# A change to a kernel

A Trainium2 kernel in Tile. Each change is traced through the code before it is run; then its result is given, and at the end why.

## The inputs

The reference program's inputs, by name, type and shape:

~~~text
x: float32 [4, 512, 512]
ctx_2048: float32 [4, 512, 512]
g_xattn: float32 [2]
g_ffn: float32 [2]
L0_xattn_w: float32 [512]
L0_xattn_u: float32 [512]
L0_ffn_w1: float32 [2048, 512]
L0_ffn_w2: float32 [2048, 512]
L0_ffn_w3: float32 [512, 2048]
L1_xattn_wq: float32 [512, 512]
L1_xattn_bq: float32 [512]
L1_xattn_wkv: float32 [1024, 512]
L1_xattn_bkv: float32 [1024]
L1_xattn_wp: float32 [512, 512]
L1_xattn_bp: float32 [512]
L1_ffn_gamma: float32 [512]
L1_ffn_W: float32 [512, 512]
~~~

## The kernel

This version passes the check below. Parts that the changes do not touch are left out, as marked.

~~~python
import math
from itertools import groupby
from contextlib import ExitStack
import concourse.bass as bass
import concourse.tile as tile
from concourse import mybir
from concourse.masks import make_identity
from concourse._compat import with_exitstack
F32 = mybir.dt.float32
F32R = mybir.dt.float32r
BF16 = mybir.dt.bfloat16
I8 = mybir.dt.int8
# ... lines 13 to 16 left out
PSUM = bass.MemoryType.PSUM
DRAM = bass.MemoryType.DRAM
P = 128
# ... lines 20 to 24 left out
def kernel_body(
    ctx: ExitStack,
# ... lines 27 to 42 left out
    gamma: bass.AP,
    wf: bass.AP,
    out: bass.AP,
):
    nc = tc.nc
    NB, T, D = x.shape
    FF = w1.shape[0]
    NT, NC, NF = T // P, D // P, FF // D
    NH, DH = 16, 32
    NP = NH // 2
    QSCALE = 1.0 / math.sqrt(DH)
    GS = 64
    ROWS = 3
    NG = D // GS
# ... lines 57 to 63 stand in the diff
    dr = ctx.enter_context(tc.tile_pool(name="scratch", bufs=1, space=DRAM))
    ident = cp.tile([P, P], F32, name="ident")
    make_identity(nc, ident)
    identb = cp.tile([P, P], BF16, name="identb")
    nc.vector.tensor_copy(identb, ident)
    ones = cp.tile([P, P], F32, name="ones")
    nc.gpsimd.memset(ones, 1.0)
    comb = cp.tile([P, 2, DH], F32, name="comb")
    for i in range(2):
        nc.vector.tensor_tensor(
            comb[:, i, :],
            ident[:, 2 * DH * i : 2 * DH * i + DH],
            ident[:, 2 * DH * i + DH : 2 * DH * (i + 1)],
            ALU.add,
# ... lines 78 to 91 left out
    gamma_b = cp.tile([P, D], F32, name="gamma_b")
    sq = cp.tile([P, NC], F32, name="sq")
    swp_b = cp.tile([P, D], F32, name="swp_b")
    coef = cp.tile([P, 4], F32, name="coef")
    wD = [[dr.tile([P, NC, D], F32, name=f"wD{m}_{f}") for f in range(NF)] for m in range(3)]
    cD = [dr.tile([P, NC, T], F32, name=f"cD{b}") for b in range(NB)]
    kD = [[dr.tile([2, P, T], F32, name=f"kD{b}_{g}") for g in range(NC)] for b in range(NB)]
    vD = [dr.tile([P, NT, D], F32, name=f"vD{b}") for b in range(NB)]
    qD = [[dr.tile([2, P, T], F32, name=f"qD{b}_{g}") for g in range(NC)] for b in range(NB)]
    def psum_tile(name, tag, dtype=F32):
        pool, bufs = psum["now"]
        return pool.tile([P, D], dtype, name=name, tag=tag, bufs=bufs[tag])
    def bank(name, dtype=F32):
        return psum_tile(name, "m", dtype)
# ... lines 106 to 114 left out
    def in_turn(ins):
        if "on" in turn:
            if "ahead" in turn:
                behind(ins, turn["ahead"])
            turn["last"] = ins
        return ins
    def next_turn():
        if "last" in turn:
            turn["ahead"] = turn["last"]
    def matmul(*args, **kwargs):
        return in_turn(nc.tensor.matmul(*args, **kwargs))
    def transpose(*args):
        return in_turn(nc.tensor.transpose(*args))
    def blocks(a):
        return a.rearrange("p (c q) -> p c q", q=P)
    def bcast(row):
        return row.unsqueeze(0).to_broadcast([P, row.shape[0]])
    def columns(row):
        return row.rearrange("(c p) -> p c", p=P)
    def rsqrt(v, n):
# ... lines 135 to 137 left out
        nc.vector.tensor_scalar(
            y.bitcast(I32), half, -1.0, float(0x5F3759DF), ALU.mult, ALU.add
        )
        for _ in range(3):
# ... lines 142 to 145 left out
            nc.vector.scalar_tensor_tensor(y2, t, 1.5, y, ALU.add, ALU.mult)
            y = y2
        return y
    def layernorm(xb, rms=False, tiles=range(NT), pinned=False):
        n = len(tiles)
        mv = sm.tile([P, n, 2], F32, name="mv", tag="mv")
        for i, t in enumerate(tiles):
# ... lines 153 to 158 left out
        if rms:
            nc.vector.tensor_scalar(v, mv[:, :, 1], LN_EPS, RMS_EPS, ALU.add, ALU.mult)
            nc.vector.tensor_tensor(v, v, mv[:, :, 1], ALU.add)
        else:
            nc.vector.tensor_scalar(v, mv[:, :, 1], LN_EPS, None, ALU.add)
        y = rsqrt(v, n)
        r = sm.tile([P, 2, n], F32, name="ln_r", tag="ln_r", bufs=6)
        nc.vector.tensor_copy(r[:, 0, :], y)
        nc.vector.scalar_tensor_tensor(r[:, 1, :], mv[:, :, 0], -1.0, y, ALU.mult, ALU.mult)
        return {t: (r[:, 0, i : i + 1], r[:, 1, i : i + 1]) for i, t in enumerate(tiles)}
    def centred(dst, xb, r, t):
        nc.scalar.activation(dst, xb[:, t, :], AF.Identity, bias=r[t][1], scale=r[t][0])
    def centred_aside(dst, xb, r, t):
        nc.gpsimd.tensor_scalar(dst, xb[:, t, :], r[t][0], r[t][1], ALU.mult, ALU.add)
    def absmax(dst, src):
        nc.vector.tensor_reduce(dst, src, AX.X, ALU.max, apply_absolute_value=True)
    def quantise(dst, src, rscale, lo, hi=127.0):
        nc.vector.tensor_scalar(src, src, rscale, hi, ALU.mult, ALU.min)
        nc.vector.tensor_scalar(src, src, lo, MAGIC, ALU.max, ALU.add)
        nc.vector.tensor_scalar(dst, src, MAGIC, None, ALU.subtract)
    def int8_scale(s, r, amax):
        nc.vector.tensor_scalar(s, amax, 1.0 / 127.0, 1e-8, ALU.mult, ALU.max)
        nc.vector.reciprocal(r, s)
    def rounded(src, r):
        nc.scalar.activation(src, src, AF.Identity, bias=magic[:, 0:1], scale=r)
    def transposed_rows(dst, src):
        pt = bank("qr_ps")
        for c in range(NC):
            transpose(pt[:, c * P : (c + 1) * P], src[:, c * P : (c + 1) * P], ident)
        nc.scalar.activation(dst, blocks(pt), AF.Identity, bias=magic[:, 1:2])
# ... lines 189 to 195 stand in the diff
                went = next(chain, None) is not None or went
                next_turn()
            if went:
                yield
    def split(half, src, bias):
        nc.scalar.activation(half[:, 0, :], src, AF.Identity, bias=bias)
        nc.vector.scalar_tensor_tensor(
            half[:, 1, :], src, bias, half[:, 0, :].bitcast(F32), ALU.add, ALU.subtract
        )
    def vectors():
        for i, g in enumerate((g_xattn, g_ffn)):
            nc.sync.dma_start(out=gates[:, 2 * i : 2 * i + 2], in_=bcast(g))
        nc.scalar.activation(gates, gates, AF.Tanh)
# ... lines 209 to 215 left out
    class Weights:
        def __init__(self, pool):
            self.pool = pool
            self.raw, self.sign, self.wT, self.ints = {}, {}, {}, {}
            self.asum = cp.tile([P, 3, NF, NC], F32, name="asum")
            self.sp = cp.tile([P, NC], F32, name="sp")
        def load(self, key, src):
            wn = self.pool.tile([P, NC, D], F32, name="wn", tag="wn", bufs=2)
            nc.sync.dma_start(out=wn, in_=src.rearrange("(j p) c -> p j c", p=P))
            self.raw[key] = wn
        def transposed(self, src, dst, alternate):
            for c in range(NC):
                pt = bank("wt_ps", BF16)
                for j in range(NC):
                    transpose(
                        pt[:, j * P : (j + 1) * P], src[:, j, c * P : (c + 1) * P], identb
                    )
                if (c + alternate) % 2:
                    nc.scalar.copy(dst(c), pt)
                else:
                    nc.vector.tensor_copy(dst(c), pt)
# ... lines 237 to 248 left out
        def signs(self, m, f, sums=True):
            sg = self.pool.tile([P, NC, D], BF16, name="sg", tag="sg", bufs=2)
# ... lines 251 to 256 left out
        def turned(self, m, f):
            wT = ring.tile([P, NC, D], F32R, name="wT", tag="w")
            self.transposed(self.sign.pop((m, f)), lambda c: wT[:, c, :], m + f)
            nc.sync.dma_start(out=wD[m][f], in_=wT.bitcast(F32))
            self.wT[m, f] = wT
# ... lines 262 to 267 left out
        def mean(self, m):
            s = sm.tile([P, 1], F32, name="asum1", tag="asum1")
            nc.vector.tensor_reduce(
                s, self.asum[:, m].rearrange("p f j -> p (f j)"), AX.X, ALU.add
            )
            return self.mean_abs(s, FF * D)
        def up_scales(self):
            nc.vector.tensor_scalar(coef[:, 0:1], self.mean(0), 0.5, None, ALU.mult)
            nc.vector.tensor_tensor(coef[:, 1:2], coef[:, 0:1], self.mean(1), ALU.mult)
        def down_scale(self):
            nc.vector.tensor_tensor(coef[:, 2:3], self.mean(2), gates[:, 2:3], ALU.mult)
        def rounded(self, key):
# ... lines 280 to 282 left out
            s = sq if key == "q" else self.sp
            r = sm.tile([P, NC], F32, name="w_r", tag="w_r")
            int8_scale(s, r, am)
            wi = self.pool.tile([P, NC, D], BF16, name="wi", tag="sg", bufs=2)
# ... lines 287 to 291 left out
        def ternary_sums(self):
            wn = self.raw["f"]
            part = sm.tile([P, GS], F32, name="w_part", tag="w_part", bufs=1)
            self.fsum = fsum = cp.tile([P, 1], F32, name="fsum")
            pieces = wn.rearrange("p j c -> p (j c)").rearrange("p (a c) -> p a c", a=GS)
            nc.vector.tensor_reduce(part, pieces, AX.X, ALU.add, apply_absolute_value=True)
            nc.vector.tensor_reduce(fsum, part, AX.X, ALU.add)
        def ternary(self):
            wn = self.raw.pop("f")
            mf = self.mean_abs(self.fsum, D * D)
            nc.vector.tensor_scalar(mf, mf, 1e-5, None, ALU.add)
            nc.vector.tensor_scalar(
                coef[:, 3:4], mf, gates[:, 3:4], 1.0 / 127.0, ALU.mult, ALU.mult
# ... lines 305 to 307 left out
            wi = self.pool.tile([P, NC, D], BF16, name="wi", tag="sg", bufs=2)
            for j in range(NC):
                quantise(wi[:, j, :], wn[:, j, :], rf, -1.0, 1.0)
            self.ints["f"] = wi
        def ints_turned(self, key):
            dst = {"q": wqT, "p": wpT, "f": wfT}[key]
            self.transposed(self.ints.pop(key), lambda c: dst[:, c, :], 0)
        def output_scales(self):
            pb = bank("pb_ps")
            for j in range(NC):
                full = self.pool.tile([P, P], F32, name="w_full", tag="w_full")
                nc.vector.tensor_copy(full, self.sp[:, j : j + 1].to_broadcast([P, P]))
                transpose(pb[:, j * P : (j + 1) * P], full, ident)
# ... lines 321 to 332 stand in the diff
        def transposed(self, dst, src):
            pt = bank("ct_ps")
            for c in range(NC):
                transpose(pt[:, c * P : (c + 1) * P], src[:, c * P : (c + 1) * P], ident)
            nc.scalar.copy(dst, blocks(pt))
        def fetch(self, b):
            if b < 2:
                cn = [
                    ff.tile([P, 2, D], F32, name="cn", tag=("xp", "hr")[b], bufs=3 - b)
                    for _ in range(2)
                ]
            else:
                whole = self.pool.tile([P, NC, D], F32, name="cn", tag="wn", bufs=2)
# ... lines 346 to 350 left out
        def load(self, b):
            if b == 1:
                cT = self.second
            else:
                cT = self.pool.tile([P, NC, T], F32, name=f"cT{b}", tag="cT")
            self.cT[b] = cT
            for t in range(NT):
# ... lines 358 to 361 left out
        def weights(self, i):
            wn = ring.tile([P, NC, D], F32, name="wkv_n", tag="w")
            half = wkv[i * D : (i + 1) * D, :]
            nc.sync.dma_start(out=wn, in_=half.rearrange("(j p) c -> p j c", p=P))
            self.raw.append(wn)
            if i:
                return
            with nc.allow_non_contiguous_dma(reason="a short vector, once"):
                nc.sync.dma_start(out=self.bkc, in_=columns(bkv[0:D]))
            nc.sync.dma_start(out=self.bv_b, in_=bcast(bkv[D : 2 * D]))
        def weights_turned(self, i):
            wn = self.raw[i]
            for j in range(NC):
                at = i * D + j * P
                self.transposed(self.wkvT[:, :, at : at + P], wn[:, j, :])
        def keys_values(self, b, tag):
            cT = self.cT[b]
            for g in range(NC):
                kp = psum_tile("k_ps", tag)
# ... lines 381 to 388 left out
                half = self.pool.tile([P, 2, T], F32R, name="k_half", tag="k_half", bufs=2)
                split(half, kp, self.bkc[:, g : g + 1])
                nc.sync.dma_start(
                    out=kD[b][g].rearrange("i p t -> p i t"), in_=half.bitcast(F32)
                )
                yield
            for t in range(NT):
                vp = psum_tile("v_ps", tag)
                for c in range(NC):
                    matmul(
                        vp,
                        lhsT=cT[:, c, t * P : (t + 1) * P],
                        rhs=self.wkvT[:, c, D : 2 * D],
# ... lines 402 to 408 stand in the diff
    def load_batch(b):
        xb = st.tile([P, NT, D], F32, name=f"xb{b}", tag="xb")
        rows = x[b].rearrange("(t p) d -> p t d", p=P)
        if b:
            nc.sync.dma_start(out=xb, in_=rows)
        else:
            for t in range(NT):
                nc.sync.dma_start(out=xb[:, t, :], in_=rows[:, t, :])
        return xb
    def wkv_layer(b, xb):
        kT = wk.tile([P, NC, T], F32, name=f"wk_k{b}", tag="wk_k")
# ... lines 420 to 423 left out
        for t in range(NT):
            xn = wk.tile([P, D], F32, name="wk_xn", tag="wk_v")
            centred(xn, xb, r, t)
            yield
            pt = bank("wk_ps")
            for c in range(NC):
                transpose(pt[:, c * P : (c + 1) * P], xn[:, c * P : (c + 1) * P], ident)
            nc.scalar.copy(kT[:, :, t * P : (t + 1) * P], blocks(pt))
        def chunk(c):
            def row(name):
                if b == 0 and c % 2:
                    return ff.tile([P, T + 1], F32, name=name, tag="ff_a", bufs=3)
                return wk.tile([P, T + 1], F32, name=name, tag=name)
            if b < 2:
                v = context.cT[b][:, c, :]
            else:
                v = wk.tile([P, T], F32, name="wk_v", tag="wk_v")
# ... lines 441 to 445 left out
            nc.vector.tensor_tensor_scan(
                o[:, 1:], w_c.to_broadcast([P, T]), k, NEG_INF, ALU.add, ALU.max
            )
            if b == 0:
                e = ring.tile([P, 4, T], F32, name="wk_e", tag="w")
            else:
                e = wk.tile([P, 4, T], F32, name="wk_e", tag="wk_e")
            z = row("wk_p")[:, 0:T]
            nc.gpsimd.tensor_tensor(z, k, o[:, 0:T], ALU.subtract)
            for i, (sign, at) in enumerate(((1.0, u_c), (-1.0, w_c), (-1.0, u_n), (1.0, w_n))):
                nc.scalar.activation(e[:, i, :], z, AF.Relu, bias=at, scale=sign)
            nc.scalar.activation(e, e, AF.Exp, scale=-1.0)
            yield True
            A, E2, E, A2 = (e[:, i, :] for i in range(4))
            q = row("wk_q")
            p = row("wk_p")
            nc.gpsimd.memset(q[:, 0:1], 0.0)
# ... lines 463 to 488 stand in the diff
        s = sm.tile([P, NG], F32, name="qg_s", tag="qg_s")
        absmax(s, grouped(src))
        nc.vector.tensor_scalar(s, s, 1e-5, 1.0 / 127.0, ALU.max, ALU.mult)
        r = sm.tile([P, NG], F32, name="qg_r", tag="qg_r")
        nc.vector.reciprocal(r, s)
        qi = ff.tile([P, D], I8, name="qg_i", tag="qg_i", bufs=1)
        nc.vector.tensor_tensor(
            grouped(qi), grouped(src), r.unsqueeze(2).to_broadcast([P, NG, GS]), ALU.mult
        )
        qb = ff.tile([P, D], BF16, name="qg_b", tag="qg_b", bufs=1)
# ... lines 499 to 503 left out
    def parts(src, tag, bufs, pool=None):
        pt = bank("tp_ps")
        for c in range(NC):
            transpose(pt[:, c * P : (c + 1) * P], src[:, c * P : (c + 1) * P], ident)
        part = (pool or ff).tile([P, 2, D], F32R, name=tag, tag=tag, bufs=bufs)
        nc.scalar.copy(part[:, 0, :], pt)
        nc.vector.tensor_tensor(
            part[:, 1, :], pt, part[:, 0, :].bitcast(F32), ALU.subtract
        )
        return part
    def ffn_layer(xb, made=None):
        r = layernorm(xb)
        xparts, wT, hparts, acc, hidden = {}, {}, {}, {}, {}
        size = NT if made else NT // 2
        def inputs(t):
            xn = ff.tile([P, D], F32, name="ff_xn", tag="ff_a", bufs=3)
            centred(xn, xb, r, t)
            hidden[t] = quantised(xn)
        def inputs_parts(t):
            last = t == 3 and made
            xparts[t] = parts(hidden.pop(t), "xp", 1 if last else 3, made.pool if last else None)
        def weights(m, f):
            if made:
                wT[m, f] = made.wT.pop((m, f))
            else:
                wT[m, f] = ring.tile([P, NC, D], F32R, name="wT", tag="w")
                nc.sync.dma_start(out=wT[m, f].bitcast(F32), in_=wD[m][f])
        def up(t, f, i):
            hp = psum_tile("ff_hp", "hp")
            part = xparts[t]
            for c in range(NC):
                for n in range(2):
                    matmul(
                        hp,
                        lhsT=part[:, n, c * P : (c + 1) * P],
                        rhs=wT[i, f][:, c, :],
                        start=(c == 0 and n == 0),
# ... lines 541 to 551 stand in the diff
        def down(t, f):
            if f == 0:
                acc[t] = psum_tile("ff_acc", "acc")
            part = hparts.pop((t, f))
            for c in range(NC):
                for n in range(2):
                    matmul(
                        acc[t],
                        lhsT=part[:, n, c * P : (c + 1) * P],
                        rhs=wT[2, f][:, c, :],
                        start=(f == 0 and c == 0 and n == 0),
                        stop=(f == NF - 1 and c == NC - 1 and n == 1),
                    )
            if f == NF - 1:
                xt = xb[:, t, :]
                nc.vector.scalar_tensor_tensor(
                    xt, acc.pop(t), coef[:, 2:3], xt, ALU.mult, ALU.add
                )
        units = [
            (size * k + i, f) for k in range(NT // size) for f in range(NF) for i in range(size)
        ]
        for t in range(size):
            if t == 3:
                inputs_parts(0)
                yield
            inputs(t)
            yield
        for t in range(1 if size > 3 else 0, size):
            inputs_parts(t)
# ... lines 581 to 616 stand in the diff
        alone = b == NB - 1
        if b not in whole:
            whole[b] = (
                pool.tile([P, NC, T], BF16, name="at_xqT", tag="at_xqT", bufs=1),
                pool.tile([P, T], F32, name="at_sxb", tag="at_sxb", bufs=1),
                pool.tile([P, NT, D], F32, name="at_o", tag="at_o", bufs=1),
            )
        xqT, sxb, o_all = whole[b]
        def row(name, dtype=F32):
            return pool.tile([P, D], dtype, name=name, tag="at_row", bufs=ROWS)
        def prepared(t, r):
# ... lines 628 to 633 stand in the diff
            full = row("at_full")[:, 0:P]
            nc.gpsimd.tensor_scalar(full, ones, s[:, 0:1], None, ALU.mult)
            yield True
            transposed_rows(xqT[:, :, t * P : (t + 1) * P], xn)
            sp = bank("sx_ps")[:, 0:P]
            transpose(sp, full, ident)
            nc.scalar.copy(sxb[:, t * P : (t + 1) * P], sp)
            nc.gpsimd.tensor_tensor(xb[:, t, :], xb[:, t, :], bp_b, ALU.add)
            yield True
        for t in tiles[::2]:
            r = layernorm(xb, tiles=range(t, t + 2))
            yield from in_steps([prepared(t, r), prepared(t + 1, r)], 1)
        qR, kR, V, PT, sums, made, lanes, out_s = {}, {}, {}, {}, {}, {}, {}, {}
        def rows(a):
            return slice(DH * a, DH * (a + 1))
        def project(g):
# ... lines 650 to 665 left out
            nc.vector.scalar_tensor_tensor(
                half[1], q, bias, half[0].bitcast(F32), ALU.add, ALU.subtract
# ... lines 668 to 670 left out
        def stack(dst, src, order):
            for a, i in enumerate(order):
# ... lines 673 to 678 left out
        def fetch_keys(p):
            kR[p] = pool.tile([P, 2, T], F32R, name="at_kR", tag="at_kR")
            stack(kR[p], kD[b][p // 2][:, pair(p), :], (0, 1, 0, 1))
        def fetch_queries(k):
            p, h = units[k]
            qR[k] = pool.tile([P, 2, 2 * P], F32R, name="at_qR", tag="at_qR", bufs=3)
            at = lo + 2 * P * h
            stack(qR[k], qD[b][p // 2][:, pair(p), at : at + 2 * P], (0, 0, 1, 1))
        def fetch_values(g):
            V[g] = pool.tile([P, NT, P], F32, name="at_V", tag="at_V")
            nc.sync.dma_start(out=V[g], in_=vD[b][:, :, g * P : (g + 1) * P])
        units = [(p, h) for p in range(NP) for h in range(len(tiles) // 2)]
        def scores(k, i, t):
            p, h = units[k]
# ... lines 693 to 699 stand in the diff
            nm = sm.tile([P, 1], F32, name="at_nm", tag="at_nm", bufs=8)
            nc.vector.tensor_reduce(nm, sp, AX.X, ALU.max, negate=True)
            lanes[k, i, t] = pool.tile([P, T], F32, name="at_P", tag="at_P", bufs=6)
            nc.scalar.activation(
                lanes[k, i, t],
                sp,
                AF.Exp,
                bias=nm,
                accum_out=sums[k][:, t, i : i + 1],
# ... lines 709 to 715 stand in the diff
                transpose(pt[:, m * P : (m + 1) * P], w[:, m * P : (m + 1) * P], ident)
            dst = PT[k][:, i, :, t * P : (t + 1) * P]
            if alone and i:
                made[k] = nc.vector.tensor_copy(dst, blocks(pt))
            else:
                made[k] = nc.scalar.copy(dst, blocks(pt))
        def values(k):
            p, h = units[k]
            acc = bank("o_ps")[:, 0 : 2 * P]
            for m in range(2):
                for i in range(2):
                    for a in range(2):
                        mm = matmul(
                            acc[rows(2 * i + a), :],
                            lhsT=V[p // 2][:, 2 * a + m, rows(2 * (p % 2) + i)],
                            rhs=PT[k][:, i, 2 * a + m, :],
                            start=(m == 0),
                            stop=(m == 1),
                        )
                        behind(mm, made[k])
            del PT[k]
            out_s[k] = pool.tile([P, 2 * P], F32, name="at_os", tag="at_os", bufs=1)
            nc.scalar.copy(out_s[k], acc)
        def collect(k):
            p, h = units[k]
            os = out_s.pop(k)
            pt = bank("ot_ps")[:, 0:P]
            for t in range(2):
                matmul(
                    pt[:, t * 64 : (t + 1) * 64],
                    lhsT=os[:, t * P : (t + 1) * P],
                    rhs=comb.rearrange("p i d -> p (i d)"),
                    start=True,
                    stop=True,
                )
            rt = sm.tile([P, 2, 2], F32, name="at_rt", tag="at_rt")
            nc.vector.reciprocal(rt, sums.pop(k))
            at = tiles[0] + 2 * h
            nc.vector.tensor_tensor(
                o_all[:, at : at + 2, p * 64 : p * 64 + 64].rearrange(
                    "p t (i d) -> p t i d", d=DH
                ),
                pt.rearrange("p (t i d) -> p t i d", i=2, d=DH),
                rt.unsqueeze(3).to_broadcast([P, 2, 2, DH]),
                ALU.mult,
            )
        project(0)
        fetch_keys(0)
        fetch_values(0)
        fetch_queries(0)
        yield
        project(1)
        fetch_queries(1)
# ... lines 769 to 799 stand in the diff
        def project_out(t):
            s = sm.tile([P, 2], F32, name="at_s", tag="at_s")
            o = o_all[:, t, :]
            absmax(s[:, 0:1], o)
            int8_scale(s[:, 0:1], s[:, 1:2], s[:, 0:1])
            rounded(o, s[:, 1:2])
            yield True
            oqT = pool.tile([P, NC, P], BF16, name="at_oqT", tag="at_oqT")
            transposed_rows(oqT, o)
            yield True
            pp = bank("p_ps")
            for c in range(NC):
                matmul(
                    pp, lhsT=oqT[:, c, :], rhs=wpT[:, c, :], start=(c == 0), stop=(c == NC - 1)
                )
            y = row("at_y")
            nc.vector.scalar_tensor_tensor(y, pp, s[:, 0:1], swp_b, ALU.mult, ALU.mult)
# ... lines 817 to 826 stand in the diff
        if r is None:
            r = layernorm(xb, rms=True, tiles=[t])
        xn = pool.tile([P, D], F32, name="tf_xn", tag="at_row", bufs=ROWS)
# ... lines 830 to 835 stand in the diff
        nc.vector.tensor_scalar(s[:, 1:2], s[:, 1:2], 127.0, None, ALU.mult)
        nc.vector.tensor_tensor(s[:, 2:3], s[:, 0:1], coef[:, 3:4], ALU.mult)
        rounded(xn, s[:, 1:2])
        yield True
        xT = pool.tile([P, NC, P], BF16, name="tf_xT", tag="at_oqT")
        transposed_rows(xT, xn)
        yield True
        fp = bank("f_ps")
        for c in range(NC):
            matmul(fp, lhsT=xT[:, c, :], rhs=wfT[:, c, :], start=(c == 0), stop=(c == NC - 1))
        xt = xb[:, t, :]
        nc.vector.scalar_tensor_tensor(xt, fp, s[:, 2:3], xt, ALU.mult, ALU.add)
        nc.sync.dma_start(out=out[b, t * P : (t + 1) * P, :], in_=xt)
        yield True
    def ternary_layer(b, xb, pool):
        r = layernorm(xb, rms=True)
        yield from in_steps([ternary(b, xb, pool, t, r) for t in range(NT)], 1)
    def next_batch(b):
        xs[b] = load_batch(b)
        yield
        yield from wkv_layer(b, xs[b])
    def late(make):
        yield from make()
    def place(line):
# ... lines 860 to 866 stand in the diff
        while lines:
            now = min(lines, key=place)
            if place(now) > until:
                return
            try:
                next(now["gen"])
                now["step"] += 1
                next_turn()
# ... lines 875 to 882 stand in the diff
        tc.tile_pool(name="boot_ps", bufs=1, space=PSUM) as boot_ps,
    ):
        psum["now"] = boot_ps, {"m": 2, "hp": 2, "acc": 4}
        context = Context(boot)
        made = Weights(boot)
        def event(place, *calls):
            def once():
                for call in calls:
                    call()
                yield
            line(once(), (place, place, 1))
        def at_us(us):
            return 0.3 * us / 88.0
        def at_unit(n):
            return 0.3 + 0.67 * n / 16.0
        xs[0] = load_batch(0)
        context.weights(0)
        context.fetch(0)
        vectors()
        context.weights(1)
        context.fetch(1)
# ... lines 904 to 910 stand in the diff
        event(at_us(34.0), lambda: context.weights_turned(1))
        event(at_us(53.0), lambda: context.load(1))
        line(
            context.keys_values(0, "acc"),
            (at_us(19.0), at_us(34.0), 4),
            (at_us(37.0), at_us(52.0), 4),
        )
        line(context.keys_values(1, "acc"), (at_us(55.0), at_us(87.0), 8))
        for k in range(2 * NF):
            f, m = divmod(k, 2)
            event(at_us(8.0 + 7.0 * k), lambda m=m, f=f: made.fetch(m, f))
            use = made.signs if f == 0 else made.magnitudes
            event(at_us(18.0 + 7.0 * k), lambda m=m, f=f, use=use: use(m, f))
        for m, us in ((0, 46.0), (1, 58.0)):
            event(at_us(us), lambda m=m: made.turned(m, 0))
        event(at_unit(0.15), made.up_scales)
        for m, f, load, sign, end in (
            (2, 0, -1.8, -0.8, -0.3),
            (0, 1, -0.65, 0.3, 1.2),
            (1, 1, 1.0, 2.2, 3.2),
            (2, 1, 1.6, 2.8, 3.6),
            (0, 2, 3.2, 4.2, 5.2),
            (1, 2, 5.0, 6.2, 7.2),
            (2, 2, 5.6, 6.8, 7.6),
            (0, 3, 7.2, 8.2, 9.2),
            (1, 3, 9.0, 10.2, 11.2),
            (2, 3, 9.6, 10.8, 11.6),
        ):
            event(at_unit(load), lambda m=m, f=f: made.fetch(m, f))
            event(at_unit(sign), lambda m=m, f=f: made.signs(m, f, m == 2))
            event(at_unit(end), lambda m=m, f=f: made.turned(m, f))
        event(at_unit(12.2), made.down_scale)
        for b, load, start in ((2, -0.7, 0.1), (3, 6.9, 8.3)):
            event(at_unit(load), lambda b=b: context.fetch(b))
            event(at_unit(start), lambda b=b: context.load(b))
            line(
                late(lambda b=b: context.keys_values(b, "m")),
                (at_unit(start + 0.2), at_unit(start + 7.4), 8),
            )
        for key, w, load in (("q", wq, 11.0), ("p", wp, 12.1), ("f", wf, 13.3)):
            event(at_unit(load), lambda key=key, w=w: made.load(key, w))
            if key == "f":
                event(at_unit(load + 0.8), made.ternary_sums)
                event(at_unit(load + 1.2), made.ternary)
            else:
                event(at_unit(load + 1.0), lambda key=key: made.rounded(key))
            event(at_unit(load + 2.0), lambda key=key: made.ints_turned(key))
        event(at_unit(14.7), made.output_scales)
        line(
# ... lines 960 to 973 stand in the diff
            early = (0.99, 1.0, 4) if b == 1 else (b - 0.19, b - 0.1, 3), (b - 0.08, b, 1)
# ... lines 975 to 995 stand in the diff
    "ctx_2048",
    "g_xattn",
    "g_ffn",
    "L0_xattn_w",
    "L0_xattn_u",
    "L0_ffn_w1",
    "L0_ffn_w2",
    "L0_ffn_w3",
    "L1_xattn_wq",
    "L1_xattn_bq",
# ... lines 1006 to 1012 left out
def kernel(**inputs):
    import numpy as _np
    import concourse.bacc as _bacc
    from concourse.bass_utils import run_bass_kernel_spmd as _run
    nc = _bacc.Bacc("TRN2", target_bir_lowering=False, num_devices=1)
    arrays, args = {}, []
    for name in _INS:
        a = _np.ascontiguousarray(inputs[name])
        arrays[f"in_{name}_dram"] = a
        args.append(
            nc.dram_tensor(
# ... lines 1024 to 1027 left out
    args.append(nc.dram_tensor("out_0_dram", shape, F32, kind="ExternalOutput").ap())
# ... lines 1029 to 1032 left out
~~~

## The check

Each version is built for the chip and then run in the instruction-level simulator with its race detector on. The run must end, and the outputs must be finite and agree with the reference within bounds. A version can fail by a data race, a semaphore race, a deadlock, NaN or inf, wrong values, a read of memory that it has not written, or a refusal by the build. The simulator fills memory that was never written with NaN and refuses most reads of bytes that still belong to an earlier tile. Tile gives a tile its slot at its first write; tiles of one tag take their slots in the order in which the code first writes them, while other ready work may be reordered; a deadlock over slots is found when the kernel is built.

## Change 1, to the kernel above

~~~diff
--- before.py
+++ after.py
@@ -57,7 +57,7 @@
     cp = ctx.enter_context(tc.tile_pool(name="const", bufs=1))
     st = ctx.enter_context(tc.tile_pool(name="state", bufs=4))
     sm = ctx.enter_context(tc.tile_pool(name="small", bufs=4))
-    ring = ctx.enter_context(tc.tile_pool(name="ring", bufs=4))
+    ring = ctx.enter_context(tc.tile_pool(name="ring", bufs=5))
     ff = ctx.enter_context(tc.tile_pool(name="ffn", bufs=2))
     wk = ctx.enter_context(tc.tile_pool(name="wkv", bufs=1))
     psum = {}
@@ -189,7 +189,7 @@
     def in_steps(chains, delay):
         ahead = []
         for j, chain in enumerate(chains):
-            ahead += [(k + delay * j, -j, chain) for k in range(6)]
+            ahead += [(k + delay * j, -j, chain) for k in range(8)]
         for _, group in groupby(sorted(ahead, key=lambda a: a[:2]), key=lambda a: a[0]):
             went = False
             for _, _, chain in group:
@@ -321,12 +321,11 @@
             nc.vector.tensor_scalar(swp_b, pb, gates[:, 1:2], None, ALU.mult)
             nc.sync.dma_start(out=bp_b, in_=bcast(bp))
             nc.vector.tensor_scalar(bp_b, bp_b, gates[:, 1:2], None, ALU.mult)
-            nc.sync.dma_start(out=gamma_b, in_=bcast(gamma))
     class Context:
         def __init__(self, pool):
             self.pool = pool
             self.bkc = pool.tile([P, NC], F32, name="bkc")
-            self.bv_b = pool.tile([P, D], F32, name="bv_b")
+            self.bv_b = gamma_b
             self.wkvT = pool.tile([P, NC, 2 * D], F32, name="wkvT")
             self.cT, self.cn, self.raw = {}, {}, []
             self.second = st.tile([P, NC, T], F32, name="cT1", tag="xb")
@@ -402,7 +401,7 @@
                         start=(c == 0),
                         stop=(c == NC - 1),
                     )
-                V = self.pool.tile([P, D], F32, name="V", tag="V", bufs=2)
+                V = self.pool.tile([P, D], F32, name="V", tag="k_half", bufs=2)
                 nc.vector.tensor_tensor(V, vp, self.bv_b, ALU.add)
                 nc.sync.dma_start(out=vD[b][:, t, :], in_=V)
                 yield
@@ -463,26 +462,29 @@
             nc.gpsimd.memset(p[:, 0:1], 0.0)
             nc.vector.tensor_tensor_scan(q[:, 1:], A2, E2, 0.0, ALU.mult, ALU.add)
             nc.gpsimd.tensor_tensor(E2, E2, v, ALU.mult)
+            den = q[:, 0:T]
+            nc.vector.tensor_tensor(den, A, den, ALU.mult)
+            yield True
             nc.vector.tensor_tensor_scan(p[:, 1:], A2, E2, 0.0, ALU.mult, ALU.add)
-            den = E2
-            nc.vector.tensor_tensor(den, A, q[:, 0:T], ALU.mult)
             nc.gpsimd.tensor_tensor(den, den, E, ALU.add)
+            nc.gpsimd.tensor_tensor(E, E, v, ALU.mult)
+            yield True
             for h in range(2):
                 half = den[:, h * (T // 2) : (h + 1) * (T // 2)]
                 nc.vector.reciprocal(half, half)
-            yield True
-            nc.gpsimd.tensor_tensor(E, E, v, ALU.mult)
             nc.gpsimd.tensor_tensor(A, A, p[:, 0:T], ALU.mult)
             nc.gpsimd.tensor_tensor(A, A, E, ALU.add)
-            nc.vector.tensor_tensor(den, A, den, ALU.mult)
+            yield True
+            y = E2
+            nc.vector.tensor_tensor(y, A, den, ALU.mult)
             yield True
             pt = bank("wy_ps")
             for t in range(NT):
-                transpose(pt[:, t * P : (t + 1) * P], den[:, t * P : (t + 1) * P], ident)
+                transpose(pt[:, t * P : (t + 1) * P], y[:, t * P : (t + 1) * P], ident)
             xc = xb[:, :, c * P : (c + 1) * P]
             nc.vector.scalar_tensor_tensor(xc, blocks(pt), gates[:, 0:1], xc, ALU.mult, ALU.add)
             yield True
-        yield from in_steps([chunk(c) for c in range(NC)], 4 if b else 2)
+        yield from in_steps([chunk(c) for c in range(NC)], 6 if b else 3)
     def grouped(a):
         return a.rearrange("p (g c) -> p g c", c=GS)
     def quantised(src):
@@ -541,11 +543,13 @@
                         stop=(c == NC - 1 and n == 1),
                     )
             return hp
-        def gate(t, f, hp):
+        def gate(hp):
             z = ff.tile([P, D], F32, name="ff_z", tag="ff_a", bufs=3)
-            nc.scalar.activation(z, hp[0], AF.Tanh, scale=coef[:, 0:1])
-            nc.vector.scalar_tensor_tensor(z, z, 1.0, hp[0], ALU.add, ALU.mult)
-            nc.vector.scalar_tensor_tensor(z, hp[1], coef[:, 1:2], z, ALU.mult, ALU.mult)
+            nc.scalar.activation(z, hp, AF.Tanh, scale=coef[:, 0:1])
+            nc.vector.scalar_tensor_tensor(z, z, 1.0, hp, ALU.add, ALU.mult)
+            return z
+        def gated(t, f, z, hp):
+            nc.vector.scalar_tensor_tensor(z, hp, coef[:, 1:2], z, ALU.mult, ALU.mult)
             hidden[t, f] = quantised(z)
         def gate_parts(t, f):
             hparts[t, f] = parts(hidden.pop((t, f)), "hr", 2)
@@ -581,36 +585,37 @@
             yield
         weights(0, 0)
         weights(1, 0)
-        for n, (t, f) in enumerate(units):
-            i = t % size
-            if i == min(1, size - 1):
-                weights(2, f)
-            after = units[n + 1] if n + 1 < len(units) else None
-            if after and after[1] != f:
-                weights(0, after[1])
-            hp = [up(t, f, 0)]
+        for n in range(len(units) + 2):
+            now = n < len(units)
+            if now:
+                t, f = units[n]
+                i = t % size
+                if i == min(1, size - 1):
+                    weights(2, f)
+                after = units[n + 1] if n + 1 < len(units) else None
+                if after and after[1] != f:
+                    weights(0, after[1])
+                z = gate(up(t, f, 0))
             yield
-            hp.append(up(t, f, 1))
-            if after and after[1] != f:
-                weights(1, after[1])
-            next_turn()
-            if n:
+            if now:
+                hp = up(t, f, 1)
+            if n > 1:
+                down(*units[n - 2])
+            if now:
+                if after and after[1] != f:
+                    weights(1, after[1])
+                gated(t, f, z, hp)
+            yield
+            if 0 < n <= len(units):
                 gate_parts(*units[n - 1])
-            gate(t, f, hp)
-            yield
-            if n:
-                down(*units[n - 1])
-            if size < NT:
+            if now and size < NT:
                 next_turn()
                 if (t, f) in ((0, 1), (1, 2)):
                     inputs(f + 1)
                 elif (t, f) in ((1, 1), (1, 3)):
                     inputs_parts(2 if f == 1 else 3)
-            yield
-        gate_parts(*units[-1])
-        yield
-        down(*units[-1])
-        yield
+            if n < len(units) + 1:
+                yield
     whole = {}
     def attention_layer(b, xb, pool, tiles=range(NT)):
         lo, n = tiles[0] * P, len(tiles) * P
@@ -628,6 +633,7 @@
             xn = row("at_xn")
             centred_aside(xn, xb, r, t)
             s = sm.tile([P, 2], F32, name="at_s", tag="at_s")
+            yield True
             absmax(s[:, 0:1], xn)
             int8_scale(s[:, 0:1], s[:, 1:2], s[:, 0:1])
             rounded(xn, s[:, 1:2])
@@ -693,7 +699,7 @@
             if k not in sums:
                 sums[k] = sm.tile([P, 2, 2], F32, name="at_sum", tag="at_sum")
             at = t * P
-            sp = psum_tile("s_ps", "hp" if alone else "m")
+            sp = psum_tile("s_ps", "hp")
             matmul(
                 sp, lhsT=qR[k][:, i, at : at + P], rhs=kR[p][:, i, :], start=True, stop=True
             )
@@ -709,7 +715,7 @@
             )
         def turned(k, i, t):
             if k not in PT:
-                PT[k] = pool.tile([P, 2, NT, 2 * P], F32, name="at_PT", tag="at_PT")
+                PT[k] = pool.tile([P, 2, NT, 2 * P], F32, name="at_PT", tag="at_PT", bufs=1)
             w = lanes.pop((k, i, t))
             pt = psum_tile("pt_ps", "acc" if alone else "m")
             for m in range(NT):
@@ -769,31 +775,37 @@
         yield
         for k in range(len(units) + 2):
             now, before = k < len(units), 0 < k <= len(units)
-            for t in range(2):
-                for stage in (0, 1) if t == 0 else (1, 0):
-                    for i in range(2):
-                        if stage == 0 and now:
-                            scores(k, i, t)
-                        if stage == 1 and before:
-                            turned(k - 1, i, t)
-                    next_turn()
-                if t == 0 and k > 1:
-                    collect(k - 2)
-                yield
-            if k > len(units):
-                break
-            if before:
-                values(k - 1)
+            for i in range(2):
+                if now:
+                    scores(k, i, 0)
+            next_turn()
+            if k > 1:
+                values(k - 2)
+            next_turn()
+            for i in range(2):
+                if before:
+                    turned(k - 1, i, 0)
+            next_turn()
+            for i in range(2):
+                if now:
+                    scores(k, i, 1)
+            yield
+            for i in range(2):
+                if before:
+                    turned(k - 1, i, 1)
+            next_turn()
+            if k > 1:
+                collect(k - 2)
             if now:
                 p, h = units[k]
                 if h == 0:
                     if p + 1 < NP:
                         fetch_keys(p + 1)
-                    if p % 2 and p // 2 + 1 < NC:
-                        fetch_values(p // 2 + 1)
                     if p % 2 == 0 and p // 2 + 2 < NC:
                         next_turn()
                         project(p // 2 + 2)
+                elif p % 2 and p // 2 + 1 < NC:
+                    fetch_values(p // 2 + 1)
                 if k + 2 < len(units):
                     fetch_queries(k + 2)
             yield
@@ -817,10 +829,9 @@
             (nc.vector if alone else nc.gpsimd).tensor_tensor(
                 xb[:, t, :], xb[:, t, :], y, ALU.add
             )
+            yield True
             if b == NB - 1:
                 yield from ternary(b, xb, pool, t, None)
-            else:
-                yield True
         yield from in_steps([project_out(t) for t in tiles], 1)
     def ternary(b, xb, pool, t, r):
         last = b == NB - 1
@@ -830,6 +841,8 @@
         (centred if last else centred_aside)(xn, xb, r, t)
         (nc.vector if last else nc.gpsimd).tensor_tensor(xn, xn, gamma_b, ALU.mult)
         s = sm.tile([P, 3], F32, name="tf_s", tag="tf_s")
+        if not last:
+            yield True
         absmax(s[:, 0:1], xn)
         nc.vector.tensor_scalar(s[:, 0:1], s[:, 0:1], 1e-5, None, ALU.add)
         nc.vector.reciprocal(s[:, 1:2], s[:, 0:1])
@@ -860,7 +873,8 @@
         k = line["step"]
         for start, end, steps in line["parts"]:
             if k < steps:
-                return start + (end - start) * k / steps
+                at = start + (end - start) * k / steps
+                return (math.floor(at * SLOTS) + 0.8) / SLOTS if line["aside"] else at
             k -= steps
         return end
     def run(until):
@@ -875,8 +889,9 @@
             except StopIteration:
                 lines.remove(now)
     lines = []
-    def line(gen, *parts):
-        lines.append({"gen": gen, "parts": parts, "step": 0})
+    SLOTS = NT * NF + 1
+    def line(gen, *parts, aside=False):
+        lines.append({"gen": gen, "parts": parts, "step": 0, "aside": aside})
     xs = {}
     with (
         tc.tile_pool(name="boot", bufs=1) as boot,
@@ -904,7 +919,7 @@
         line(
             wkv_layer(0, xs[0]),
             (at_us(3.0), at_us(16.0), 4),
-            (at_us(18.0), at_us(67.0), 10),
+            (at_us(18.0), at_us(69.0), 15),
         )
         event(at_us(5.0), lambda: context.weights_turned(0))
         event(at_us(17.0), lambda: context.load(0))
@@ -960,14 +975,17 @@
             late(lambda: ffn_layer(xs[0], made)),
             (at_us(65.0), at_us(86.0), 8),
             (at_unit(0), at_unit(16), 48),
-            (at_unit(16.1), at_unit(16.4), 2),
-        )
-        line(next_batch(1), (at_unit(0.5), at_unit(0.5), 1), (at_unit(1.3), at_unit(13.8), 21))
+            (at_unit(16), at_unit(16.4), 5),
+        )
+        line(next_batch(1), (at_unit(0.5), at_unit(0.5), 1), (at_unit(1.3), at_unit(13.8), 28))
         run(0.99)
-    line(next_batch(2), (1.0, 1.0, 1), (1.04, 1.8, 21))
-    line(next_batch(3), (2.0, 2.0, 1), (2.04, 2.8, 21))
+    nc.sync.dma_start(out=gamma_b, in_=bcast(gamma))
+    for b in (2, 3):
+        line(
+            next_batch(b), (b - 1.0, b - 1.0, 1), (b - 0.96, b - 0.2, 28), aside=True
+        )
     ps = ctx.enter_context(tc.tile_pool(name="ps", bufs=1, space=PSUM))
-    psum["now"] = ps, {"m": 4, "hp": 2, "acc": 2}
+    psum["now"] = ps, {"m": 3, "hp": 3, "acc": 2}
     at = ctx.enter_context(tc.tile_pool(name="att", bufs=2))
     for b in range(NB):
         if b:
@@ -975,21 +993,26 @@
             line(
                 late(lambda b=b: ffn_layer(xs[b])),
                 *((early[0],) if b == 1 else early),
-                (b, b + 1.0, 48),
-                (b + 1.01, b + 1.05, 2),
-            )
-        start = b + 1.0 + 3 / 16 + 1 / 96 - 0.02 * b
-        end = start + 0.95
+                (b, b + 16 / SLOTS, 48),
+                (b + 16 / SLOTS, b + 17.67 / SLOTS, 5),
+            )
+        start = b + 1 + 3.1 / SLOTS
+        end = start + 18 / SLOTS
         line(
             late(lambda b=b: attention_layer(b, xs[b], at)),
-            (b + 1.0 if b == 0 else b + 0.7, b + 1.03 if b == 0 else b + 0.9, 3),
-            (b + 1.06, b + 1.12, 3),
-            (b + 1.12, b + 1.13, 2),
-            (start, end, 53),
-            (end, end + 0.15, 6),
+            (b + 1.0 if b == 0 else b + 0.7, b + 1.03 if b == 0 else b + 0.9, 4),
+            (b + 1 + 0.75 / SLOTS, b + 1 + 2.0 / SLOTS, 4),
+            (b + 1 + 2.05 / SLOTS, b + 1 + 2.45 / SLOTS, 2),
+            (start, end, 36),
+            (end, end + 2.4 / SLOTS, 6),
+            (end + 2.4 / SLOTS, end + 3.4 / SLOTS, 4),
         )
         if b < NB - 1:
-            line(late(lambda b=b: ternary_layer(b, xs[b], at)), (end + 0.18, end + 0.35, 6))
+            line(
+                late(lambda b=b: ternary_layer(b, xs[b], at)),
+                (end + 3 / SLOTS, end + 8 / SLOTS, 7),
+                aside=True,
+            )
     run(NB + 9)
 _INS = [
     "x",
~~~

### Trace

1. The hunks, in order.
   - Pool `ring`: 4 slots become 5 for tag "w".
   - `in_steps`: 8 steps per chain instead of 6.
   - The `gamma_b` load leaves `output_scales`. `bv_b` becomes an alias of `gamma_b`. `V` moves to tag "k_half".
   - `chunk`: `den` lives in `q`, `y` in `E2`, with two more yields. Delays go from 4/2 to 6/3.
   - FFN: `gate`/`gated` are split, and `down` trails by two units (tags ff_a, hr, hp, acc).
   - `prepared`: one more yield. `s_ps` always uses "hp". `at_PT` has one slot. The attention loop is reordered and `fetch_values` is moved. `project_out` and `ternary` get extra yields.
   - `place` can round "aside" lines to slots. `SLOTS` = 17. Line times and PSUM counts (3, 3, 2) change. `gamma_b` is loaded after `run(0.99)`.

2. Sizes. `NH*DH` gives D = 512 and NC = 4. `t == 3` matches NT = 4, and the FFN list with f up to 3 gives NF = 4. A ring slot is 4*512*4 = 8 KiB. While boot is open, growth is 8 - 2 (`bv_b`) - 4 (two V slots) = 2 KiB. Later `at_PT` gives back 16 KiB. Several pools are partly left out, so no total can be formed. PSUM: 3+3+2 = 8 banks, and boot is still 2+2+4 = 8.

3. Does the alias of `gamma_b` clash? Its last reader as a bias is `keys_values(3)`, whose 8 calls lie between units 8.5 and 15.7, and unit 15.7 is 0.3+0.67*15.7/16 = 0.957. `run(0.99)` therefore issues them all, and the gamma DMA comes after. The first gamma reader is `ternary`, later still. This closes.

4. Ring order. n0, n1, e0, e1, e2 fill five slots. wT(0,0) at 46 us takes a slot freed at 5 us, e3 one freed by `weights_turned(1)` at 34, and wT(1,0) at 58 that of e0. wT(2,0) takes e1's. Later wT(2,1) at unit 3.6 needs wT(0,0), last read by `up(3,0,0)` at unit 3.0. wT(1,2) at 7.2 needs wT(2,0), last read by `down(3,0)` at n = 5. wT(2,3) at 11.6 needs wT(0,2), last read at 11.0. No cycle is seen.

5. `chunk` arithmetic. `den = A*q` is in place with equal indices, and the second scan reads `E2*v` before `y` overwrites it. `den += E` is written before `E *= v`. Then A = A*p + E*v and y = A/den. The formula is unchanged. Odd and even chunks of batch 0 overlap, but chunks of one parity do not (0..5, then 6..11), so the one-slot rows are free in time.

6. Call counts. `chunk` has 6 printed yields. For b = 0 with delay 3, chunk 3 occupies groups 9..14: 15 groups, equal to the constant 15. For b > 0 with delay 6: 24 groups plus 4 tile yields = 28, equal to the constant. So the left-out lines 420 to 423 and 441 to 445 add no yield. The write to `xb`, `nc.vector.scalar_tensor_tensor(xc, blocks(pt), ...)`, is in each chunk's sixth step. For chunk 3 of batch 0 that is group 14.

7. When is group 14 traced, relative to the FFN that reads `xb`? Calls 0..3 of `wkv_layer(0)` use the first part. Call 4 finishes the last tile and runs group 0. Group k is call 4+k, hence index k of `(at_us(18.0), at_us(69.0), 15)`. Group 14 stands at 18 + 51*14/15 = 65.6 us. The FFN line begins at `(at_us(65.0), at_us(86.0), 8)`, with index 0 at 65.0. `run` takes `min(lines, key=place)`, so the FFN's first call comes first. Before the change group 9 stood at 18 + 49*9/10 = 62.1, ahead of 65.0.

8. What does that first call do? It executes `r = layernorm(xb)` over all four tiles, then `inputs(0)` with `centred(xn, xb, r, t)`. Both read columns 384..511 of `xb` before chunk 3's contribution is added. Tile derives dependences from the traced order, so the later write merely waits for these reads. There is no race and no uninitialised byte: the data are old. Tiles 1..3 are centred at 67.6 and later, with new columns but statistics from the old ones.

9. Does the same occur for batches 2 and 3? `next_batch(2)` is aside with parts (1.0, 1.0, 1), (1.04, 1.8, 28). Call 0 is the load, calls 1..4 the tiles, and group 23 is index 27. Its raw place is 1.04 + 0.76*27/28 = 1.77286, times 17 = 30.14, floor 30, giving 30.8/17 = 1.81176. The FFN of batch 2 starts at b - 0.19 = 1.81. Again it is picked first, so `layernorm` and `inputs(0)` precede the last chunk's write. Batch 3: index 27 has raw 2.77286, times 17 = 47.14, place 47.8/17 = 2.81176, against 2.81. The order is the same. Batch 1 ends by unit 13.8 (0.878), before 0.99, and is sound.

10. FFN loop. ff_a: at n = 3, z2, the xn of tile 2 and z3 are live, three slots, and step 2 frees z2 and xn. At n = 7, z6, z7 and the xn of tile 3 are live, three again. hr: parts n-1 are made in step 2 of n and used in step 1 of n+1, so two slots suffice. Yields: 16*3 + 3 + 2 = 53 = 48 + 5. The last `down` is at index 4 of 5: (16 + 1.34)/17 = 1.020 after b, before attention's second pair at b + 1 + 0.75/17 = 1.044. For b = 0 it is at 0.983, before 1.0. Closed.

11. Attention. `values(k-2)` precedes the first `turned(k-1, ...)`, so one `at_PT` slot is enough. at_P peaks at 4 + 2 = 6 of 6. V: `fetch_values(g+1)` at k = 4g+3 needs V[g-1], last used at k = 4g+1. `out_s` is written and collected in the same trip. Two yields times 18 trips = 36. For the last batch `project_out` with `ternary` gives 3 + 3 = 6 yields, within 8.

12. Weighing. No deadlock, race or unwritten read appeared. Steps 7 to 9 show three of four batches whose FFN uses `xb` before the final quarter of the wkv result is added. This is fixed by the traced order, so it holds on every schedule. The effect scales with `gates[:, 0:1]` and passes through normalisation and quantisation. Small gates and loose bounds could hide it. The forecast is finite outputs that differ from the reference.

Verdict before the run: it gives wrong values (chance of passing: 13 in 100).

### Result

The version read memory that it had not written, or went out of bounds.

~~~text
RuntimeError: Attempt to read data for sbuf tensor coef_103 (id: 24) accessed memory that's uninitialized
~~~

## Trying a fix

The message names `coef`. `up_scales` writes columns 0 and 1 and is traced at `at_unit(0.15)`, or 0.306. The batch 0 FFN has 8 prologue yields, so its first unit step stands at `at_unit(0)`, or 0.300. The change puts `z = gate(up(t, f, 0))` there, and its Tanh reads `coef[:, 0:1]` before any write. Formerly `gate` ran one step later, at unit 0.33. With the split `gate` kept, the repair must trace `up_scales` before unit 0, but after the last `made.magnitudes` event at 67 us. Moving the event keeps the split `gate`. The same slip of order, steps 7 to 9, lets the FFN of batches 0, 2 and 3 read `xb` before its last wkv write. Later FFN starts cure that and leave the stretched wkv pipeline alone.

~~~diff
--- before.py
+++ after.py
@@ -939,5 +939,5 @@
         for m, us in ((0, 46.0), (1, 58.0)):
             event(at_us(us), lambda m=m: made.turned(m, 0))
-        event(at_unit(0.15), made.up_scales)
+        event(at_unit(-0.1), made.up_scales)
         for m, f, load, sign, end in (
             (2, 0, -1.8, -0.8, -0.3),
@@ -974,5 +974,5 @@
         line(
             late(lambda: ffn_layer(xs[0], made)),
-            (at_us(65.0), at_us(86.0), 8),
+            (at_us(69.5), at_us(86.0), 8),
             (at_unit(0), at_unit(16), 48),
             (at_unit(16), at_unit(16.4), 5),
@@ -990,5 +990,5 @@
     for b in range(NB):
         if b:
-            early = (0.99, 1.0, 4) if b == 1 else (b - 0.19, b - 0.1, 3), (b - 0.08, b, 1)
+            early = (0.99, 1.0, 4) if b == 1 else (b - 0.185, b - 0.1, 3), (b - 0.08, b, 1)
             line(
                 late(lambda b=b: ffn_layer(xs[b])),
~~~

`up_scales` now stands at 0.296, after all its sums and before the first `gate` at 0.300. The batch 0 FFN starts at 69.5 us, past the wkv line's end of 69; batches 2 and 3 start at 1.815 and 2.815, past 1.81176 and 2.81176. No tile or slot is added, and the order of ring tiles stays. The remaining risk is a second fault in the reordered attention, its PSUM counts, or left-out lines. Chance of passing: 80 in 100.

The patched version passed the check.

The run confirms that the patched version passes; it was not run on a chip. Moving `up_scales` cures the fault, since the write is now traced before the Tanh that reads it. The later FFN starts do put the wkv writes first.

## Why change 1 failed

`run` takes the lowest place first, and a read that is traced before any write of its bytes gets no dependence on that write; Tile orders the write after the read instead. Before the change, the first call of the FFN's unit part held the weight calls and `up(t, f, 0)`, and neither reads a coefficient. The deciding order can be read from the code. A chip would scale the first tile's Tanh by leftover SBUF bytes (not run).

The trace in hindsight. Step 10 followed the split FFN loop but checked only slots, yield counts and the place of the last `down`. It never placed `gate`'s operand `coef[:, 0:1]` against `made.up_scales`, although both places were computable from printed lines. The claim of step 12 that no unwritten read appeared therefore does not hold. Step 2 also has a wrong size: one `at_PT` slot is 2*4*256*4 bytes, or 8 KiB, so going from two slots to one gives back 8 KiB and not 16 KiB; the failure does not turn on it.

Steps 7 to 9 used the right method, comparing `place` values, on another pair: the last chunk's write to `xb` against `layernorm`. Their figures recount correctly (65.6 us against 65.0, 1.81176 against 1.81). The failing run stopped at the unwritten read, and the patched version removes both orders at once. Step 12 itself named small gates and loose bounds as a possible cover. Even a real error in the values shows only when outputs are compared, so a fault that stops the run earlier had to be looked for first.

To carry over. When a software-pipelined loop is split so that a consumer moves to an earlier call, recompute that call's place and compare it with the place of every separately scheduled event that writes its operands, small coefficient tiles included.
